# A change to a kernel

A Trainium2 kernel in raw Bass. Each change is traced through the code before it is run; then its result is given, and at the end why.

## The inputs

From the reference program:

~~~python
kernel_name = 'mk_adj_resnorm_d2_adj_r2_2f964a'
~~~

The reference program's inputs, by name, type and shape:

~~~text
x: float32 [4096, 128]
adj: float32 [4096, 4096]
L0_gnn_gat_W: float32 [3, 128, 128]
L0_gnn_gat_a: float32 [3, 256, 1]
L0_gnn_edge_Wih: float32 [384, 128]
L0_gnn_edge_Whh: float32 [384, 128]
L0_gnn_edge_bih: float32 [384]
L0_gnn_edge_bhh: float32 [384]
L0_gnn_node_Wih: float32 [384, 128]
L0_gnn_node_Whh: float32 [384, 128]
L0_gnn_node_bih: float32 [384]
L0_gnn_node_bhh: float32 [384]
L1_gnn_W_proj: float32 [128, 128]
L1_gnn_b_proj: float32 [128]
L1_gnn_W_gcn: float32 [128, 128]
L1_gnn_b_gcn: float32 [128]
~~~

## The kernel

This version passes the check below. Parts that the changes do not touch are left out, as marked.

~~~python
import math
from contextlib import ExitStack
import concourse.bass as bass
from concourse import mybir
ALU = mybir.AluOpType
ACT = mybir.ActivationFunctionType
AX_X = mybir.AxisListType.X
F32 = mybir.dt.float32
F32R = mybir.dt.float32r
BF16 = mybir.dt.bfloat16
I32 = mybir.dt.int32
P = 128
N = 4096
H = 128
HEADS = 3
NB = N // P
CHUNK = 4
CW = CHUNK * P
NCHUNK = NB // CHUNK
GRP = 8
NGRP = NB // GRP
QUARTER = N // 4
PIECE = 4
PW = PIECE * CW
NPIECE = NB // PIECE
# ... lines 26 to 34 left out
ROWS = 32
LEVELS = 10
SPAN = 151.0
TOP = 80.0
# ... lines 39 to 46 left out
LOWEST = -3.0e38
# ... lines 48 to 65 left out
def piece_of(n):
    if n < len(FIRST):
        return FIRST[n]
    c, g = divmod(n, NPIECE)
# ... lines 70 to 75 left out
def load_piece(engine, dram, pieces, loaded, n):
    c, g = piece_of(n)
    engine.dma_start(pieces[:, n % RING, :, :], dram["adj_c"][c, :, g * PIECE:(g + 1) * PIECE, :]).then_inc(loaded[n % RING], 16)
def loads_of(n):
    return 16 * sum((m >= BY_TILE) + (m in X_WITH) for m in range(n % RING, n + 1, RING))
def wait_piece(engine, loaded, tile_loaded, cleared, n):
    c, g = piece_of(n)
    if n < BY_TILE:
        for j in range(PIECE):
# ... lines 85 to 95 left out
def tables_in(ring):
    flat = ring[:, :, :, :].rearrange("p s k n -> p s (k n)")
    at = 0
# ... lines 99 to 101 left out
        words, at = flat[:, 0, at:at + n], at + n
# ... lines 103 to 108 left out
    tables["minus_e"] = view({"t": NB, "h": NE})
    tables["top_col"], tables["back_col"] = view({"a": 1}), view({"a": 1})
    tables["parts"] = flat[:, RING - 1, 0:NB * HEADS * LINES // 2].bitcast(BF16).rearrange("p (t h q) -> p t h q", h=HEADS, q=LINES)
    return tables
def last_ns_in(ring):
    c = NCHUNK - 1
    return ring[:, SUMS_SLOT + c // PIECE, c % PIECE, :]
def support_phase(nc, sem, dram, keep):
    w_ready, x_t_ready, const_ready = sem("a_w"), sem("a_x_t"), sem("a_const")
    exps, parts_made, small = sem("a_exps"), sem("a_parts"), sem("a_small")
    loaded = [sem(f"a_loaded{s}") for s in range(RING)]
    tile_loaded = [[sem(f"a_tile_loaded{n}{j}") for j in range(PIECE)] for n in range(BY_TILE)]
# ... lines 121 to 127 left out
    with ExitStack() as ctx:
# ... lines 129 to 153 left out
        x_sb, uv_parts, ident, off_diag, ones, mask = (keep[k] for k in ("x_sb", "uv_parts", "ident", "off_diag", "ones", "mask"))
        e_cols, levels = keep["e_cols"], keep["levels"]
        table, base, top_col, back_col, lev, ref, dist, value, value_parts, one_hot, parts, minus_e = (
            keep["tables"][k] for k in ("table", "base", "top_col", "back_col", "lev", "ref", "dist", "value", "value_parts", "one_hot",
                                        "parts", "minus_e"))
        offsets, index = levels[:, 0:LEVELS], levels[:, 2 * LEVELS:3 * LEVELS]
        part = [uv_parts[:, :, 1 + k * NUV:1 + (k + 1) * NUV] for k in range(NPART)]
        def load_x(engine, n):
            g = piece_of(n)[1]
            engine.dma_start(x_sb[:, g * PIECE:(g + 1) * PIECE, :], dram["x_p"][:, g * PIECE:(g + 1) * PIECE, :]).then_inc(loaded[n % RING], 16)
        def sync_program(sp):
            for n in range(NPIECES):
# ... lines 166 to 174 left out
                else:
                    for j in range(PIECE):
                        sp.dma_start(pieces[:, n, j, :], dram["adj_c"][c, :, g * PIECE + j, :]).then_inc(tile_loaded[n][j], 16)
# ... lines 178 to 190 left out
        def scalar_program(act):
            def count_below(n):
# ... lines 193 to 195 left out
                nc.scalar.activation(signs[:, :], pieces[:, n % RING, :, :].rearrange("p k n -> p (k n)"), ACT.Relu, scale=-1.0, saturate=False,
# ... lines 197 to 214 left out
            for j in range(PIECE):
# ... lines 216 to 223 left out
            for n in range(NPIECES):
                count_below(n)
                c, g = divmod(n, NPIECE)
# ... lines 227 to 235 left out
            act.wait_ge(small, 13)
            nc.scalar.activation(value[:, :, :], dist[:, :, :], ACT.Exp, bias=top_col[:, :]).then_inc(exps, 1)
            act.wait_ge(e_kept, 3)
            nc.scalar.mul(minus_e[:, :, :], keep["e_cols"][:, :, :], -1.0).then_inc(exps, 1)
# ... lines 240 to 242 left out
        def vector_program(dve):
            nc.vector.memset(uv_parts[:, :, :], 0.0).then_inc(filled, 1)
            nc.vector.memset(ones[:, :], 1.0).then_inc(filled, 1)
# ... lines 246 to 248 left out
            def make_mask(n):
                c, g = piece_of(n)
                wait_piece(dve, loaded, tile_loaded, cleared, n)
                nc.vector.tensor_scalar(mask[:, c, g * PIECE:(g + 1) * PIECE, :], pieces[:, n % RING, :, :], 0.0, None, ALU.is_gt, saturate=False
                                        ).then_inc(masked, 1)
            def cut(tiles):
                n = tiles.stop - tiles.start
                nc.vector.tensor_tensor(one_hot[:, tiles, :, :], lev[:, tiles, :].unsqueeze(3).broadcast_to([P, n, HEADS, LEVELS]),
                                        index.unsqueeze(1).unsqueeze(1).broadcast_to([P, n, HEADS, LEVELS]), ALU.is_equal
# ... lines 258 to 291 left out
            for k in range(NPART):
                nc.vector.tensor_copy(part[k], uv[:, :, :]).then_inc(split, 1)
                dve.wait_ge(split, 2 * k + 1)
                if k < NPART - 1:
                    nc.vector.tensor_tensor(uv[:, :, :], uv[:, :, :], part[k], ALU.subtract).then_inc(split, 1)
                    dve.wait_ge(split, 2 * k + 2)
            for n in range(MASKS_FIRST, NPIECES):
                make_mask(n)
                c, g = divmod(n, NPIECE)
# ... lines 301 to 308 left out
            dve.wait_ge(flag_step, 2)
            nc.vector.tensor_scalar(ends[:, 1:2], low[:, :], -1.0, None, ALU.mult).then_inc(top_set, 1)
            dve.wait_ge(signed, NPIECES)
            nc.vector.tensor_reduce(below[:, :], below_zero[:, :], AX_X, ALU.add).then_inc(flag_step, 1)
            dve.wait_ge(topped, 1)
            nc.vector.tensor_reduce(found[:, 1:3, :], end_ps[0:1, 0:2 * P].rearrange("p (w q j) -> p w j q", w=2, j=ROWS), AX_X, ALU.max
                                    ).then_inc(top_set, 1)
            dve.wait_ge(top_set, 2)
            nc.vector.tensor_tensor(found[:, 0, :], found[:, 1, :], found[:, 2, :], ALU.add).then_inc(flag_step, 1)
            dve.wait_ge(flag_step, 4)
            nc.vector.tensor_tensor(held[:, :, :], found[:, :, 0:NE], limits[:, :, :], ALU.is_le).then_inc(flag_step, 1)
            dve.wait_ge(flag_step, 5)
            nc.vector.tensor_reduce(all_held[:, :], held[:, :, :].rearrange("p w j -> p (w j)"), AX_X, ALU.add).then_inc(flag_step, 1)
            dve.wait_ge(e_turned, NCHUNK)
            for b in range(2):
                nc.vector.tensor_copy(keep["e_cols"][:, b * NB // 2:(b + 1) * NB // 2, :],
                                      e_turns[b][:, :].rearrange("p (t j) -> p t j", j=ROWS)[:, :, 0:NE]).then_inc(e_kept, 1)
            dve.wait_ge(topped, 2)
            nc.vector.tensor_copy(keep["e_max"][:, :], end_ps[:, 2 * P:2 * P + NE]).then_inc(e_kept, 1)
            dve.wait_ge(e_kept, 3)
            dve.wait_ge(ns_done, NPIECES - NPIECE + LAST_EARLY + 1)
            dve.wait_ge(signed, NPIECES)
            e = keep["e_cols"][:, :, 1:NE]
            top = keep["e_max"][:, 1:NE].unsqueeze(1).broadcast_to([P, NB, HEADS])
            nc.vector.memset(parts[:, :, :, NPART * LEVELS:LINES], 0.0).then_inc(parts_made, 1)
            for j in range(2):
                nc.vector.tensor_tensor(table[:, j, :, :], offsets.unsqueeze(1).broadcast_to([P, HEADS, LEVELS]),
# ... lines 336 to 342 stand in the diff
            dve.wait_ge(small, 8)
            nc.vector.tensor_scalar(lev[:, :, :], lev[:, :, :], ROUND, None, ALU.add).then_inc(small, 1)
            dve.wait_ge(small, 9)
            nc.vector.tensor_scalar(lev[:, :, :], lev[:, :, :], -ROUND, 0.0, ALU.add, ALU.max).then_inc(small, 1)
            dve.wait_ge(small, 10)
            nc.vector.tensor_scalar(ref[:, :, :], lev[:, :, :], -SPAN, None, ALU.mult).then_inc(small, 1)
            dve.wait_ge(small, 11)
            nc.vector.tensor_tensor(ref[:, :, :], ref[:, :, :], top, ALU.add).then_inc(small, 1)
            dve.wait_ge(small, 12)
            nc.vector.tensor_tensor(dist[:, :, :], e, ref[:, :, :], ALU.subtract).then_inc(small, 1)
            halves = [slice(0, NB // 2), slice(NB // 2, NB)]
            cut(halves[0])
            cut(halves[1])
            dve.wait_ge(exps, 1)
            for s in range(NPART):
                nc.vector.tensor_copy(value_parts[:, s, :, :], value[:, :, :]).then_inc(small, 1)
                dve.wait_ge(small, 14 + 2 * s)
                if s < NPART - 1:
                    nc.vector.tensor_tensor(value[:, :, :], value[:, :, :], value_parts[:, s, :, :], ALU.subtract).then_inc(small, 1)
                    dve.wait_ge(small, 15 + 2 * s)
            dve.wait_ge(totals, 1)
            nc.vector.tensor_scalar(safe[:, 0:1], e_ps[0:1, 3 * P:3 * P + 1], 0.0, None, ALU.is_le).then_inc(flag_step, 1)
            nc.vector.tensor_scalar(safe[:, 1:2], all_held[:, :], 3.0 * NE, None, ALU.is_ge).then_inc(flag_step, 1)
            dve.wait_ge(flag_step, 8)
            nc.vector.tensor_tensor(keep["flags"][0:1, 0:1], safe[:, 0:1], safe[:, 1:2], ALU.mult).then_inc(flag_step, 1)
            nc.vector.tensor_copy(keep["flags"][0:1, 1:2], held[0:1, 1, 0:1]).then_inc(flag_step, 1)
            dve.wait_ge(parts_made, 3)
            for tiles in halves:
                n = tiles.stop - tiles.start
                for s in range(NPART):
                    nc.vector.tensor_tensor(parts[:, tiles, :, s * LEVELS:(s + 1) * LEVELS], one_hot[:, tiles, :, :],
                                            value_parts[:, s, tiles, :].unsqueeze(3).broadcast_to([P, n, HEADS, LEVELS]), ALU.mult
                                            ).then_inc(parts_made, 1)
        def tensor_program(pe):
            def ns_products(n, first=0, end=PIECE):
# ... lines 378 to 383 left out
                for j in range(first, end):
                    if n < BY_TILE:
                        pe.wait_ge(tile_loaded[n][j], 16)
                    mm = nc.tensor.matmul(ns_ps[c % 2][:, :], x_sb[:, g * PIECE + j, :], pieces[:, n % RING, j, :], start=at == 0 and j == 0,
                                          stop=at == NPIECE - 1 and j == PIECE - 1)
                if end == PIECE:
                    mm.then_inc(ns_done, 1)
            def pos_products(c, first=0, end=NPIECE):
# ... lines 392 to 396 left out
                for i in range(first * PIECE, end * PIECE):
                    q, k = i % CHUNK, (i // PIECE if c < 2 else piece_of(NPIECE * c + i // PIECE)[1]) * PIECE + i % PIECE
# ... lines 399 to 411 left out
            def turn_e(c):
                pe.wait_ge(e_made, c + 1)
                b, at = divmod(c, CHUNK)
# ... lines 415 to 419 left out
            for n in range(UV_AFTER + 1):
# ... lines 421 to 423 left out
                if n == NPIECE - 4:
                    pe.wait_ge(w_ready, 32)
                    for h in range(HEADS):
                        last = nc.tensor.matmul(w6_ps[:, 2 * h:2 * h + 2], w_t[:, h, :], a_sb[:, h, :], start=True, stop=True)
                    last.then_inc(folded, 1)
            pe.wait_ge(folded_out, 2)
            pe.wait_ge(x_t_ready, 16 * NCHUNK)
            for c in range(NCHUNK):
                q = c % CHUNK
                last = nc.tensor.matmul(pos_ps[c // CHUNK][q * ROWS:(q + 1) * ROWS, :], w6[:, :], x_t[:, c * CW:(c + 1) * CW], start=True, stop=True)
            last.then_inc(uv_t_done, 1)
# ... lines 435 to 437 left out
            for b in range(2):
                for r in range(CHUNK):
                    last = nc.tensor.transpose((uv_ps, end_ps)[b][:, r * P:(r + 1) * P], prod_sb[b][:, r * P:(r + 1) * P], ident[:, :])
            last.then_inc(uv_done, 1)
# ... lines 442 to 479 left out
            nc.tensor.matmul(e_ps[0:1, 3 * P:3 * P + 1], below[:, :], ones[:, :], start=True, stop=True).then_inc(totals, 1)
            ns_products(at + 2)
        def tensor_last(pe):
            b, g = (NCHUNK - 1) % 2, piece_of(NPIECES - 1)[1]
            wait_piece(pe, loaded, tile_loaded, cleared, NPIECES - 1)
            for j in range(PIECE):
                mm = nc.tensor.matmul(ns_ps[b][:, :], x_sb[:, g * PIECE + j, :], pieces[:, (NPIECES - 1) % RING, j, :], start=False, stop=j == PIECE - 1)
# ... lines 487 to 497 left out
def signed_scores_phase(nc, sem, dram, keep):
# ... lines 499 to 504 left out
    with ExitStack() as ctx:
# ... lines 506 to 561 left out
        def _(pe):
            pe.sem_inc(mask_free, 2)
            pe.wait_ge(sel_loaded, 16)
            with pe.Fori(0, NCHUNK // 2) as i:
                for b in range(2):
                    c = 2 * i + b
                    pe.wait_ge(products_out, 2 * (c + 1))
                    for g in range(NGRP):
                        pe.wait_ge(masked, NGRP * c + g + 1)
                        for j in range(GRP):
                            k = g * GRP + j
                            cols = slice(j * P, (j + 1) * P)
                            first, last = k == 0, k == NB - 1
                            nc.tensor.matmul(pos_ps[b][0:NST, :].rearrange("p (r n) -> p r n", n=P), uv_parts[:, k, 0:NST],
                                             pos[g % 2][:, :, cols], start=first, stop=last)
                            mm = nc.tensor.matmul(neg_ps[b][0:NST, :].rearrange("p (r n) -> p r n", n=P), uv_parts[:, k, 0:NST],
                                                  neg[g % 2][:, :, cols], start=first, stop=last)
# ... lines 579 to 602 left out
SLOTS = 3
LEAD = 3
S_SLOTS = LEAD + 1
# ... lines 606 to 611 left out
    before = (b - 1) % parities
    return u + NUNIT - max(v for v in range(NUNIT) if slot_of(v, before) == slot_of(u, b))
def signed_attention_phase(nc, sem, dram, keep):
    tag, sets = "s", 1
    ahead = max(S_SLOTS, *(1 + units_since(u, b, sets) for u in range(SLOTS) for b in range(sets)))
# ... lines 617 to 626 left out
    with ExitStack() as ctx:
# ... lines 628 to 630 left out
        bias = [m.sb(f"{tag}bias{b}", [P, N], BF16) for b in range(sets)]
# ... lines 632 to 647 left out
        def _(sp):
# ... lines 649 to 652 left out
            def load_cols(t):
                for k in range(COLS):
                    sp.wait_ge(scaled, NUNIT // COLS * (COLS * t + k - 1) + ahead)
# ... lines 656 to 664 left out
        def _(pool):
            per_tile = 8
            pool.wait_ge(diag_made, 1)
            with pool.Fori(0, NB // sets) as i:
                for b in range(sets):
                    t = sets * i + b
                    pool.wait_ge(bias_made, per_tile * (t + 1))
                    for buf in (bias[b], bias_neg):
# ... lines 673 to 675 left out
        def _(act):
# ... lines 677 to 679 left out
            def make_bias(t, b, more=True):
                for k in range(4):
                    piece = slice(k * QUARTER, (k + 1) * QUARTER)
# ... lines 683 to 685 left out
                    sign = bias_neg[:, piece]
# ... lines 687 to 692 left out
                    nc.scalar.activation(bias[b][:, piece], sign, ACT.Copy, bias=NEG_INF, scale=-NEG_INF).then_inc(bias_made, 1)
                    act.wait_ge(bias_made, 8 * t + 2 * k + 1)
                    nc.scalar.activation(sign, sign, ACT.Copy, bias=NEG_INF, scale=NEG_INF).then_inc(bias_made, 1)
            def make_exps(t, b):
                for h in range(HEADS):
# ... lines 698 to 700 left out
                    nc.scalar.activation(q[b][:, h, :], q[b][:, h, :], ACT.Exp, bias=neg_max[:, b, h:h + 1],
                                         accum_out=den[:, bass.ds(t, 1), h]).then_inc(exps_done, 1)
            def store_y(t, s, i):
                act.wait_ge(multiplied, NUNIT * (t + 1) + ahead)
# ... lines 705 to 727 left out
        def _(dve):
            def logits(t, b, h):
# ... lines 730 to 733 left out
                ttr = nc.vector.tensor_tensor_reduce(q[b][:, h, :], bias[b][:, :], e_pos[:, h, :], 1.0, LOWEST,
# ... lines 735 to 744 left out
            def scale_units(t, b):
                for u in range(NUNIT):
# ... lines 747 to 752 left out
                    dve.wait_ge(multiplied, n - S_SLOTS + 1 + ahead)
                    a = cols[u // per % 2][:, (u % per) * UNIT * P:(u % per + 1) * UNIT * P]
                    a = a.rearrange("p (k r) -> p k r", r=P).unsqueeze(2).broadcast_to([P, UNIT, HEADS, P])
# ... lines 756 to 759 left out
            dve.sem_inc(scaled, ahead)
# ... lines 761 to 769 left out
        def _(pe):
            def transposes(t, b, u):
# ... lines 772 to 774 left out
                pe.wait_ge(scaled, NUNIT * t + u - units_since(u, b, sets) + 1 + ahead)
# ... lines 776 to 780 left out
            def products(t, b, y, u):
                pe.wait_ge(scaled, NUNIT * t + u + 1 + ahead)
# ... lines 783 to 788 left out
                for u in range(NUNIT):
                    if u < NUNIT - LEAD:
                        transposes(t, b, u + LEAD)
                    elif more:
                        transposes(t + 1, (b + 1) % sets, u + LEAD - NUNIT)
                    if u == 0:
                        pe.wait_ge(y_out, t + 1)
                    products(t, b, y, u)
            pe.sem_inc(transposed, NUNIT * sets)
            pe.sem_inc(multiplied, ahead)
            for u in range(LEAD):
                transposes(0, 0, u)
            with pe.Fori(0, NB // 2 - 1) as i:
                for y in range(2):
                    tile(2 * i + y, y % sets, y)
            tile(NB - 2, 0, 0)
            tile(NB - 1, 1 % sets, 1, more=False)
def load_small(nc, engine, dram, keep, diagonal=True):
    with nc.allow_non_contiguous_dma(reason="biases and the diagonal"):
        for j, k in enumerate(KINDS):
            for s, w in enumerate(("_bih", "_bhh")):
                engine.dma_start(keep["biases"][:, j, s, :], dram[k + w].rearrange("(g p) -> p g", p=P)
                                 ).then_inc(keep["small_loaded"], 16)
        if not diagonal:
            return
        engine.dma_start(keep["diag"][:, :], dram["adj"].rearrange("a b -> (a b)")[0:N * N:N + 1]
                         .rearrange("(t p) -> p t", p=P)).then_inc(keep["small_loaded"], 16)
# ... lines 816 to 821 stand in the diff
A_RING = 5
EARLY = 5
AT_FIRST = 2
SUMS_SLOT = 1
SHIFT_AT = (0, 22528)
PIECES_AT = SHIFT_AT[0] + 2 * HEADS * CW
TERMS_AT = PIECES_AT + A_RING * PW
Y_AT = SHIFT_AT[1] + 2 * HEADS * CW
ES_AT = NCHUNK * N - N
G_RING = 11
G_AT = (G_RING + 1) * PW
X1T_AT = G_RING * PW
H2T_AT = X1T_AT + 2 * CW
NEWTON = 3
ROOT_STEPS = 3 + 3 * NEWTON
ROOT_SEED = 1597463007.0
POOL_STEPS = 3 + 4 * NEWTON
ROOT_ON_ACT = NCHUNK - 1
READY = 3
W_SLOT, IN_SLOT = 3, 4
BUFFERS = ("edge_hid_n", "edge_r", "edge_z", "edge_n", "change", "both", "node_hid_n", "node_r",
           "node_z", "node_n", "mix")
BUFFER_SLOTS = (1, 2, 0)
END_PARTS = [(c, 0, CHUNK) for c in range(NCHUNK - 1)] + [(NCHUNK - 1, 0, CHUNK - 1), (NCHUNK - 1, CHUNK - 1, CHUNK)]
BIAS_FIRST = (len(END_PARTS) - 1,)
WEIGHT_LOADS = 8
CENTER_AT = (5, 10)
CENTER_KEPT_AT = (5, 20)
SCALED_BY_DVE = (NCHUNK - 2, NCHUNK - 1)
READS = ("z", "hid_n", "r")
def tail_programs(nc, sem, dram, keep, banks, m):
# ... lines 853 to 873 left out
    spare = ring[:, BUFFER_SLOTS[len(BUFFERS) // PIECE], len(BUFFERS) % PIECE, :]
# ... lines 875 to 877 left out
    buf = {name: ring[:, BUFFER_SLOTS[i // PIECE], i % PIECE, :] for i, name in enumerate(BUFFERS)}
# ... lines 879 to 899 left out
    def piece(u):
        return flat[:, u % G_RING * PW:(u % G_RING + 1) * PW]
# ... lines 902 to 916 left out
    def load_unit(sp, u):
        c, g = divmod(u, NPIECE)
        sp.dma_start(piece(u).rearrange("p (k n) -> p k n", n=CW), dram["adj_c"][c, :, g * PIECE:(g + 1) * PIECE, :]
                     ).then_inc(loaded[u % G_RING], 16)
    def square_a(dve, u):
        dve.wait_ge(loaded[u % G_RING], 16 * (u // G_RING + 1))
        nc.vector.scalar_tensor_tensor(piece(u), piece(u), 0.0, piece(u), ALU.max, ALU.mult).then_inc(squared_a, 1)
    def tanh(act, u):
        act.wait_ge(squared_a, u + 1)
        nc.scalar.activation(piece(u), piece(u), ACT.Tanh).then_inc(filtered, 1)
    def make_biases(dve):
# ... lines 928 to 935 left out
        nc.vector.tensor_scalar(center, ident[:, :], 1.0 / H, None, ALU.subtract).then_inc(bias_step, 1)
# ... lines 937 to 943 left out
    def pool_tail(pool):
        for c in range(NCHUNK):
# ... lines 946 to 960 left out
            if c not in SCALED_BY_DVE:
                pool.wait_ge(scaled, CHUNK * (c + 1))
                h = pre_h[c % 2].rearrange("p (r f) -> p r f", f=H)
                nc.gpsimd.tensor_tensor(h, h, b_proj.unsqueeze(1).broadcast_to([P, CHUNK, H]), ALU.add).then_inc(biased, 1)
# ... lines 965 to 980 left out
    def scalar_tail(act, es_take_out, es_out):
        def read_z(k, c):
# ... lines 983 to 986 left out
            nc.scalar.activation(z[k], gate_ps["z"][:, :], ACT.Tanh, bias=gate_bias[k]["z"], scale=0.5).then_inc(gates_read[k], 1)
        def read_hid(k, c):
            act.wait_ge(gates_made[k], 4 * c + 2)
            nc.scalar.activation(hid_n[k], gate_ps["hid_n"][:, :], ACT.Identity, bias=gate_bias[k]["hid_n"]).then_inc(gates_read[k], 1)
        def read_r(k, c):
            act.wait_ge(gates_made[k], 4 * c + 3)
            nc.scalar.activation(r[k], gate_ps["r"][:, :], ACT.Tanh, bias=gate_bias[k]["r"], scale=0.5).then_inc(gates_read[k], 1)
        def make_n(k, c):
# ... lines 995 to 997 left out
            nc.scalar.activation(n[k], hid_n[k], ACT.Tanh, bias=gate_bias[k]["in_n"]).then_inc(n_made[k], 1)
        def scale_h(c):
# ... lines 1000 to 1003 left out
            for q in range(CHUNK):
                t = CHUNK * c + q
                nc.scalar.activation(pre_h[c % 2][:, q * P:(q + 1) * P], h_ps[c % 2][:, q * P:(q + 1) * P], ACT.Identity,
                                     scale=root[:, t:t + 1]).then_inc(scaled, 1)
# ... lines 1008 to 1053 left out
        for u in range(NPIECE, NPIECES):
            tanh(act, u)
            c, g = divmod(u, NPIECE)
# ... lines 1057 to 1063 left out
    def vector_tail(dve):
# ... lines 1065 to 1081 left out
        def weigh_n(k, c):
# ... lines 1083 to 1086 left out
            nc.vector.scalar_tensor_tensor(out, z[k], 1.0, n[k], ALU.subtract, ALU.mult).then_inc(cell_step[k], 1)
        def make_y(c):
# ... lines 1089 to 1098 left out
            nc.vector.tensor_tensor(both, mix, change, ALU.subtract).then_inc(cells, 1)
# ... lines 1100 to 1114 left out
        def normalize(tiles, out, roots, sem_out):
            for t in range(tiles.start, tiles.stop):
                nc.vector.tensor_scalar(x1[:, t, :], x1[:, t, :], out[:, t, 0:1], roots[:, t:t + 1], ALU.subtract, ALU.mult).then_inc(sem_out, 1)
# ... lines 1118 to 1122 left out
        def add_x1(i):
# ... lines 1124 to 1127 left out
            if i not in BIAS_FIRST:
                out = with_bias[:, 0:n * H].rearrange("p (r f) -> p r f", f=H)
                nc.vector.tensor_tensor(out, source, b_gcn.unsqueeze(1).broadcast_to([P, n, H]), ALU.add).then_inc(y2_step, 1)
# ... lines 1131 to 1181 left out
        for u in range(NPIECE, NPIECES):
            square_a(dve, u)
            c, g = divmod(u, NPIECE)
# ... lines 1185 to 1197 left out
    def tensor_tail(pe, combine, es_out):
# ... lines 1199 to 1226 left out
        def graph(u, i, q=0, end=CHUNK, tiles=range(PIECE)):
            c, g = divmod(u, NPIECE)
# ... lines 1229 to 1238 left out
            for j in tiles:
                k = g * PIECE + j
                mm = nc.tensor.matmul(f_ps[i % len(f_ps)][:, q * P:end * P], g_all[:, k, :], piece(u)[:, j * CW + q * P:j * CW + end * P],
                                      start=k == 0, stop=k == NB - 1)
            if tiles.stop == PIECE:
# ... lines 1244 to 1286 left out
        for u in range(2, end * NPIECE):
            c, g = divmod(u, NPIECE)
# ... lines 1289 to 1291 left out
        last = len(END_PARTS) - 1
# ... lines 1293 to 1296 left out
        bias_first(last)
        for u in range(end * NPIECE, NPIECES):
            graph(u, last, CHUNK - 1, CHUNK)
            if u == end * NPIECE + 1:
                feed(end)
        feed(last)
    return load_weights, load_in, load_diag, load_unit, square_a, make_biases, center_weights, keep_center, sync_tail, pool_tail, scalar_tail, vector_tail, tensor_tail
def on_dve(k):
    return 1 if k in (2, 4) or (k >= 12 and k % 2 == 0) else 2
def middle_phase(nc, sem, dram, keep):
    sums_done, sums_out, turned, step, shift_exps, move_exps, gaps_made, shifts_made, shifts_turned, shifts_out = (
        sem("l_" + n) for n in ("sums_done", "sums_out", "turned", "step", "shift_exps", "move_exps", "gaps_made", "shifts_made",
# ... lines 1309 to 1311 left out
    shift_loaded = [sem("q_shift_loaded0"), sem("q_shift_loaded1")]
    parts_made, minus_e_made = sem("a_parts"), sem("a_exps")
    w_ready, cleared, gaps_dve, gaps_act, exped, terms, terms_used, y_scaled, es_done, es_out = (
        sem("q_" + n) for n in ("w", "cleared", "gaps_dve", "gaps_act", "exped", "terms", "terms_used", "y_scaled", "es_done",
                                "es_out"))
    with ExitStack() as ctx:
        m = Mem(nc, ctx)
        mask, e_cols, e_max, ident, levels = (keep[k] for k in ("mask", "e_cols", "e_max", "ident", "levels"))
        x_sb, off_diag, es, ones = (keep[k] for k in ("x_sb", "off_diag", "es", "ones"))
        gat_w = m.sb("t_gat_w", [P, HEADS, H])
        table, base, back_col, parts, minus_e = (keep["tables"][k] for k in ("table", "base", "back_col", "parts", "minus_e"))
        sums_sb = [keep["ring"][:, SUMS_SLOT + g // PIECE, g % PIECE, :] for g in range(NGROUP)]
# ... lines 1324 to 1332 left out
        def place(at, n):
            return flat[:, at:at + n]
        def last_group(c):
            return (HEADS * (c + 1) - 1) // STRIPS
        def freed(at, n):
            return last_group((at + n - 1) // N) + 1
        def piece_at(n):
            return PIECES_AT + n % A_RING * PW
        def piece(n):
            return place(piece_at(n), PW).rearrange("p (k n) -> p k n", n=CW)
        def term_at(n):
            return TERMS_AT + n % T_SLOTS * HEADS * CW
        def term(n):
            return place(term_at(n), HEADS * CW).rearrange("p (h n) -> p h n", n=CW)
        def shift_of(c):
            return place(SHIFT_AT[c % 2], 2 * HEADS * CW).rearrange("p (h w n) -> p w h n", w=2, n=CW)
        def y_sb(c):
            return place(Y_AT, HEADS * CW).rearrange("p (h n) -> p h n", n=CW)
# ... lines 1351 to 1354 left out
        (load_weights, load_in, load_diag, load_unit, square_a, make_biases, center_weights, keep_center, sync_tail, pool_tail, scalar_tail, vector_tail,
         tensor_tail) = tail_programs(
            nc, sem, dram, keep, y_ps[0] + [rows_ps] + y_ps[1] + [es_ps], m)
        def sync_program(sp):
            def load_shift(c):
                for g in range(last_group(c - 1) + 1 if c else 0, last_group(c) + 1):
                    sp.wait_ge(stored[g % 2], 16 * (g // 2 + 1))
                sp.dma_start(place(SHIFT_AT[c % 2], 2 * HEADS * CW),
                             dram["shifts"][HEADS * c:HEADS * (c + 1), :, :].rearrange("u a n -> (u a n)").partition_broadcast(P)
                             ).then_inc(shift_loaded[c % 2], 16)
            sp.wait_ge(sem("a_ns_done"), NPIECES)
            sp.wait_ge(sem("a_masked"), NPIECES)
            sp.wait_ge(sem("a_signed"), NPIECES)
            sp.wait_ge(parts_made, 9)
            sp.wait_ge(minus_e_made, 2)
            sp.dma_start(gat_w[:, :, :], dram["gat_W"]).then_inc(w_ready, 16)
            load_small(nc, sp, dram, keep, diagonal=False)
            load_weights(sp)
            for n in range(NPIECES):
                if n == 2:
                    load_shift(0)
                c, g = divmod(n, NPIECE)
                if n >= A_RING:
                    sp.wait_ge(terms, PIECE * (n - A_RING + 1))
                else:
                    sp.wait_ge(sums_done, freed(piece_at(n), PW))
                sp.dma_start(piece(n), dram["adj_c"][c, :, g * PIECE:(g + 1) * PIECE, :]).then_inc(loaded[n % A_RING], 16)
# ... lines 1382 to 1388 stand in the diff
            sp.wait_ge(sums_done, NGROUP)
# ... lines 1390 to 1396 stand in the diff
                    sp.wait_ge(terms, PIECE * (last + 1))
                load_unit(sp, u)
            sp.wait_ge(terms_used, NB * NCHUNK)
            sp.wait_ge(y_scaled, HEADS * NCHUNK)
            for c in range(2):
                load_diag(sp, c)
            sync_tail(sp)
        def gpsimd_program(pool):
            for c in range(NCHUNK):
                n = NPIECE * c + c
                pool.wait_ge(loaded[n % A_RING], 16 * (n // A_RING + 1))
                for r in range(CHUNK):
                    one = piece(n)[:, r, r * P:(r + 1) * P]
                    nc.gpsimd.tensor_tensor(one, one, off_diag[:, :], ALU.mult).then_inc(cleared, 1)
            pool_tail(pool)
        def scalar_program(act):
            def take_out(c):
                act.wait_ge(sums_done, c + 1)
                nc.scalar.copy(sums_sb[c], sums_ps[c % 2][:, :]).then_inc(sums_out, 1)
            def gap_exps(c):
                act.wait_ge(step, STEPS * c + 5)
                if c:
                    act.wait_ge(step, STEPS * (c - 1) + 7)
                nc.scalar.activation(shift_exp[:, :, :, :], gaps[:, :, :, :], ACT.Exp, scale=0.5).then_inc(shift_exps, 1)
            def move_exps_of(c):
                act.wait_ge(step, STEPS * c + 11)
                nc.scalar.activation(moved[:, :, :], moved[:, :, :], ACT.Exp, bias=back_col[:, :]).then_inc(move_exps, 1)
            def rows_out(c):
                act.wait_ge(shifts_turned, c + 1)
                nc.scalar.copy(shift_rows[:, c, :], rows_ps[0:2 * STRIPS * CHUNK, 0:P]).then_inc(shifts_out, 1)
                act.wait_ge(shifts_out, c + 1)
                if c >= 2:
                    act.wait_ge(stored[c % 2], 16 * (c // 2))
                act.dma_start(dram["shifts"][STRIPS * c:STRIPS * (c + 1), :, :].rearrange("u a n -> (u a) n"), shift_rows[:, c, :]).then_inc(stored[c % 2], 16)
# ... lines 1431 to 1437 stand in the diff
                if n >= T_SLOTS:
# ... lines 1439 to 1452 stand in the diff
                take_out(g)
                if 1 <= g <= AT_FIRST:
                    gap_exps(g - 1)
# ... lines 1456 to 1466 stand in the diff
                if c + AT_FIRST < NGROUP:
                    if k == 21:
                        gap_exps(c + AT_FIRST)
                    if k == 25:
                        move_exps_of(c + AT_FIRST)
                    if k == 30:
                        rows_out(c + AT_FIRST)
                if n // NB and n % NB == 12:
                    es_take_out(n // NB - 1)
                if (c, k) == CENTER_KEPT_AT:
                    keep_center(act, rows_ps)
            scalar_tail(act, es_take_out, es_out)
        def vector_program(dve):
            def chain_levels(c):
                n = STEPS * c
                dve.wait_ge(turned, c + 1)
                flat_sums, flat_ranks = (t[:, :, :, :].rearrange("p t u l -> p (t u) l") for t in (sums, ranks))
                nc.vector.tensor_reduce(flat_sums, turned_ps[min(c, 1)][:, :, :].rearrange("p t (u q) -> p (t u) q", q=LINES)[:, :, 0:NPART * LEVELS]
                                        .rearrange("p t (s l) -> p t l s", l=LEVELS), AX_X, ALU.add).then_inc(step, 1)
                dve.wait_ge(step, n + 1)
                nc.vector.scalar_tensor_tensor(flat_ranks, flat_sums, 0.0, weight.unsqueeze(1).broadcast_to([P, CHUNK * STRIPS, LEVELS]),
                                               ALU.is_gt, ALU.mult).then_inc(step, 1)
                dve.wait_ge(step, n + 2)
                nc.vector.tensor_reduce(rank[:, :, :], ranks[:, :, :, :], AX_X, ALU.max).then_inc(step, 1)
                dve.wait_ge(step, n + 3)
                nc.vector.scalar_tensor_tensor(mid_shift[:, :, :], rank[:, :, :], SPAN,
                                               bases[:, heads_of(c)].unsqueeze(1).broadcast_to([P, CHUNK, STRIPS]), ALU.mult, ALU.add
                                               ).then_inc(step, 1)
                dve.wait_ge(step, n + 4)
                nc.vector.tensor_tensor(gaps[:, :, :, :], middle[:, heads_of(c), :].unsqueeze(1).broadcast_to([P, CHUNK, STRIPS, LEVELS]),
                                        mid_shift[:, :, :].unsqueeze(3).broadcast_to([P, CHUNK, STRIPS, LEVELS]), ALU.subtract
# ... lines 1498 to 1500 left out
            def chain_shift(c):
# ... lines 1502 to 1508 left out
                nc.vector.tensor_reduce(den[:, :, :], ranks[:, :, :, :], AX_X, ALU.add).then_inc(step, 1)
                dve.wait_ge(step, n + 8)
                nc.vector.tensor_scalar(den[:, :, :], den[:, :, :], TINY, None, ALU.max).then_inc(step, 1)
                dve.wait_ge(step, n + 9)
                nc.vector.tensor_scalar(log_den[:, :, :], den[:, :, :].bitcast(I32), LOG_STEP, LOG_ZERO + MARGIN - TOP, ALU.mult, ALU.add
                                        ).then_inc(step, 1)
                dve.wait_ge(step, n + 10)
                if c >= 2:
                    dve.wait_ge(shifts_turned, c - 1)
                nc.vector.tensor_tensor(shift, mid_shift[:, :, :], log_den[:, :, :], ALU.add).then_inc(shifts_made, 1)
                dve.wait_ge(shifts_made, 2 * c + 1)
                nc.vector.tensor_tensor(moved[:, :, :], mid_shift[:, :, :], shift, ALU.subtract).then_inc(step, 1)
            def chain_den(c):
                n, out = STEPS * c, shifts[c % 2]
                dve.wait_ge(move_exps, c + 1)
                nc.vector.tensor_tensor(den[:, :, :], den[:, :, :], moved[:, :, :], ALU.mult).then_inc(step, 1)
                dve.wait_ge(step, n + 12)
                nc.vector.tensor_scalar(den[:, :, :], den[:, :, :], float(HEADS), None, ALU.mult).then_inc(step, 1)
                dve.wait_ge(step, n + STEPS)
                nc.vector.reciprocal(out[:, :, 1, :].rearrange("p u t -> p t u"), den[:, :, :]).then_inc(shifts_made, 1)
            def scale_y(c):
                if c:
                    dve.wait_ge(es_done, c)
                else:
                    dve.wait_ge(sums_done, freed(Y_AT, HEADS * CW))
                dve.wait_ge(terms_used, NB * (c + 1))
# ... lines 1535 to 1552 stand in the diff
                at = NPIECE * c + g
                dve.wait_ge(exped, n + 1)
                if g == c:
                    dve.wait_ge(cleared, CHUNK * (c + 1))
# ... lines 1557 to 1575 stand in the diff
                        chain_levels(c + AT_FIRST)
                    if k == 22:
                        chain_shift(c + AT_FIRST)
                    if k == 26:
                        chain_den(c + AT_FIRST)
                if n // NB and n % NB == AHEAD:
                    scale_y(n // NB - 1)
            square_a(dve, 0)
            scale_y(NCHUNK - 1)
            vector_tail(dve)
        def tensor_program(pe):
            def turn_sums(c):
                pe.wait_ge(sums_out, c + 1)
                if c >= 2:
                    pe.wait_ge(step, STEPS * (c - 1) + 1)
                if c > AT_FIRST:
                    pe.wait_ge(es_out, c - AT_FIRST)
                for r in range(CHUNK):
                    mm = nc.tensor.transpose(turned_ps[min(c, 1)][:, r, :], sums_sb[c][:, r * P:(r + 1) * P], ident[:, :])
                mm.then_inc(turned, 1)
            def turn_shifts(c):
                pe.wait_ge(shifts_made, 2 * (c + 1))
                if c:
                    pe.wait_ge(shifts_out, c)
                nc.tensor.transpose(rows_ps[0:2 * STRIPS * CHUNK, 0:P], shifts[c % 2][:, :, :, :].rearrange("p u w t -> p (u w t)"),
                                    ident[:, :]).then_inc(shifts_turned, 1)
            def combine(c):
                pe.wait_ge(y_scaled, HEADS * (c + 1))
# ... lines 1604 to 1609 left out
            def level_sums(g):
                if g >= 2:
                    pe.wait_ge(sums_out, g - 1)
                for k in range(NB):
                    if g == 0 and k in (0, NB // 2):
                        pe.wait_ge(parts_made, 6 if k == 0 else 9)
                    for s in range(STRIPS):
                        c, h = divmod(STRIPS * g + s, HEADS)
# ... lines 1618 to 1623 left out
                mm.then_inc(sums_done, 1)
# ... lines 1625 to 1628 left out
            for c in range(NCHUNK):
# ... lines 1630 to 1634 left out
                for k in range(NB):
                    n = NB * c + k
                    pe.wait_ge(terms, n + 1)
                    for h in range(HEADS):
                        mm = nc.tensor.matmul(y_ps[c % 2][h][:, :], x_sb[:, k, :], term(n)[:, h, :], start=k == 0, stop=k == NB - 1)
                    mm.then_inc(terms_used, 1)
# ... lines 1641 to 1717 left out
def gate_phase(nc, sem, dram, keep):
# ... lines 1719 to 1724 left out
    with ExitStack() as ctx:
# ... lines 1726 to 1792 left out
        def _(act):
            def read_gates(k, c):
                made = gates_made[k]
                act.wait_ge(made, 4 * c + 1)
                nc.scalar.activation(hid_n[k][:, :], ps[k]["hid_n"][:, :], ACT.Identity, bias=gate_bias[k]["hid_n"]).then_inc(gates_read[k], 1)
                for j, (g, out) in enumerate((("r", r), ("z", z))):
                    act.wait_ge(made, 4 * c + 2 + j)
                    nc.scalar.activation(out[k][:, :], ps[k][g][:, :], ACT.Tanh, bias=gate_bias[k][g], scale=0.5).then_inc(gates_read[k], 1)
            def make_n(k, c):
                act.wait_ge(pre_step[k], 2 * (c + 1))
                nc.scalar.activation(n[k][:, :], pre[k][:, :], ACT.Tanh, bias=gate_bias[k]["in_n"]).then_inc(n_made[k], 1)
# ... lines 1804 to 1824 left out
        def _(dve):
# ... lines 1826 to 1832 left out
            def make_cell(k, c, b):
                out, step = cell[k][:, :], cell_step[k]
                dve.wait_ge(n_made[k], c + 1)
                nc.vector.tensor_tensor(out, x_t[b][:, :], n[k][:, :], ALU.subtract).then_inc(step, 1)
# ... lines 1837 to 1847 left out
            def center(c):
# ... lines 1849 to 1855 left out
                nc.vector.tensor_tensor(y, y, mu.unsqueeze(2).broadcast_to([P, CHUNK, H]), ALU.subtract).then_inc(centered, 1)
# ... lines 1857 to 1881 left out
    stage(0, 0, 0, before=False, after=True, long_before=False)
    stage(1, 1, 0, before=True, after=True, long_before=False)
# ... lines 1884 to 1887 left out
def norm_phase(nc, sem, dram, keep):
# ... lines 1889 to 1891 left out
    with ExitStack() as ctx:
# ... lines 1893 to 1903 left out
        def _(sp):
            sp.dma_start(w_proj[:, :], dram["W_proj"]).then_inc(w_loaded, 16)
            sp.dma_start(w_gcn[:, :], dram["W_gcn"]).then_inc(w_loaded, 16)
            sp.dma_start(b_proj[:, :], dram["b_proj"].unsqueeze(1)).then_inc(w_loaded, 16)
# ... lines 1908 to 1910 left out
        def _(dve):
            dve.wait_ge(keep["squared"], NB + 1)
            inverse_roots(nc, dve, var[:, :], root[:, :], keep["square_sums"][:, :], var_made, rooted)
            def finish_x(c):
                rows = slice(c * CHUNK, (c + 1) * CHUNK)
                nc.vector.tensor_tensor(x1[:, rows, :], x1[:, rows, :], root[:, rows].unsqueeze(2).broadcast_to([P, CHUNK, H]),
# ... lines 1917 to 1927 left out
        def _(act):
# ... lines 1929 to 1931 left out
            for c in range(NCHUNK + 1):
                if c < NCHUNK:
                    act.wait_ge(projected, c + 1)
                    nc.scalar.activation(h2_t[c % 2][:, :], h2_ps[c % 2][:, :], ACT.Tanh, bias=b_proj[:, :]).then_inc(activated, 1)
# ... lines 1936 to 1981 left out
def graph_phase(nc, sem, dram, keep, source):
# ... lines 1983 to 1990 left out
    with ExitStack() as ctx:
# ... lines 1992 to 2004 left out
        def _(sp):
            sp.dma_start(b_gcn[:, :], dram["b_gcn"].unsqueeze(1)).then_inc(b_loaded, 16)
# ... lines 2007 to 2025 left out
        def _(dve):
# ... lines 2027 to 2031 left out
            def add_x1(c, b):
# ... lines 2033 to 2042 left out
                nc.vector.tensor_tensor(y, y, mu.unsqueeze(2).broadcast_to([P, CHUNK, H]), ALU.subtract).then_inc(centered, 1)
            def finish(part, first, end):
# ... lines 2045 to 2047 left out
                for c in range(first, end):
                    rows = slice(c * CHUNK, (c + 1) * CHUNK)
                    nc.vector.tensor_tensor(y2[:, rows, :], y2[:, rows, :], root[:, rows].unsqueeze(2).broadcast_to([P, CHUNK, H]),
# ... lines 2051 to 2063 left out
        def _(act):
# ... lines 2065 to 2067 left out
            def relu(c, b):
                act.wait_ge(products, NGRP * (c + 1))
                act.wait_ge(turned, c + 1)
                nc.scalar.activation(feat_t[b][:, :], f_ps[b][:, :], ACT.Relu, bias=b_gcn[:, :]).then_inc(relu_done, 1)
# ... lines 2072 to 2193 left out
def build(nc, dram):
    with ExitStack() as top:
# ... lines 2196 to 2201 left out
        keep = {
            "ident": m.sb("ident", [P, P]),
            "off_diag": m.sb("off_diag", [P, P]),
            "ones": m.sb("ones", [P, 1]),
# ... lines 2206 to 2216 left out
            "e_cols": m.sb("e_cols", [P, NB, NE]),
# ... lines 2218 to 2220 left out
        with ExitStack() as ahead:
            keep["mask"] = Mem(nc, ahead).sb("mask", [P, NCHUNK, NB, CW], F8)
            keep["flat"] = keep["mask"][:, :, :, :].rearrange("p c k n -> p (c k n)").bitcast(F32)
            ring = ahead.enter_context(ExitStack())
            keep["ring"] = Mem(nc, ring).sb("pieces", [P, RING, PIECE, CW])
            keep["tables"] = tables_in(keep["ring"])
            fast = support_phase(nc, sem, dram, keep)
            with nc.If(fast):
                keep["es"] = keep["flat"][:, ES_AT:ES_AT + N]
                middle_phase(nc, sem, dram, keep)
                ahead.close()
        spare.extend(sems[name] for name in sorted(sems) if name.startswith(("l_", "q_", "h_")))
        with nc.Else():
            nc.all_engine_barrier()
            with ExitStack() as last:
                keep["tag"] = "s_"
                ml = Mem(nc, last, keep["tag"])
# ... lines 2238 to 2242 left out
                with ExitStack() as ahead:
                    keep["first_a_t"] = Mem(nc, ahead, keep["tag"]).sb("first_a_t", [P, CHUNK, N])
# ... lines 2245 to 2255 left out
def host_constants():
# ... lines 2257 to 2272 left out
    levels = np.broadcast_to(levels, (P, levels.size))
# ... lines 2274 to 2310 left out
~~~

## The check

Each version is built for the chip and then run in the instruction-level simulator with its race detector on. The run must end, and the outputs must be finite and agree with the reference within bounds. A version can fail by a data race, a semaphore race, a deadlock, NaN or inf, wrong values, a read of memory that it has not written, or a refusal by the build. The simulator fills memory that was never written with NaN and refuses most reads of bytes that still belong to an earlier tile. The race detector takes semaphore waits and drains, with what follows from them, as order. Queue order serves between TensorE's matmuls and transposes, except in the row-tile case below; on another engine it does not order a compute instruction's write after an earlier compute instruction's read, whatever the distance. It also counts as data races, when nothing orders them, two engines on one PSUM bank and 32-partition quadrant, reads included; two matmuls from different row tiles of one tiling mode into one bank and quadrant; and two Pool instructions in which different Q7 cores both read or both write the same 16 partitions, the cores being counted from each operand's start partition. A wait on an engine's compute instruction covers its earlier compute instructions. Most reads of SBUF or PSUM bytes last written under another tensor's name are refused, padding included.

## Change 1, to the kernel above

~~~diff
--- before.py
+++ after.py
@@ -336,7 +336,7 @@
                                         keep["e_max"][:, 1:NE].unsqueeze(2).broadcast_to([P, HEADS, LEVELS]), ALU.add).then_inc(small, 1)
                 nc.vector.tensor_scalar(base[:, j, :], keep["e_max"][:, 1:NE], -SPAN * LEVELS, None, ALU.add).then_inc(small, 1)
             nc.vector.memset(top_col[:, :], TOP).then_inc(small, 1)
-            nc.vector.memset(back_col[:, :], MARGIN - TOP).then_inc(small, 1)
+            nc.vector.memset(back_col[:, :], MARGIN - TOP - 1.0).then_inc(small, 1)
             nc.vector.tensor_tensor(dist[:, :, :], top, e, ALU.subtract).then_inc(small, 1)
             dve.wait_ge(small, 7)
             nc.vector.tensor_scalar(lev[:, :, :], dist[:, :, :], 1.0 / SPAN, -0.5, ALU.mult, ALU.add).then_inc(small, 1)
@@ -816,6 +816,7 @@
 STEPS = 13
 LOG_STEP, LOG_ZERO = math.log(2.0) / (1 << 23), -127.0 * math.log(2.0) + 0.03
 MARGIN = 1.0
+LARGEST = 3.0e38
 ROUND = 12582912.0
 T_SLOTS = 6
 AHEAD = 3
@@ -1382,7 +1383,7 @@
                 if g == 5 and c + 1 < NCHUNK:
                     if c:
                         sp.wait_ge(y_scaled, HEADS * c)
-                        sp.wait_ge(gaps_act, NB * c)
+                        sp.wait_ge(exped, NB * c)
                     else:
                         sp.wait_ge(sums_done, freed(SHIFT_AT[1], 2 * HEADS * CW))
                     load_shift(c + 1)
@@ -1390,7 +1391,7 @@
             for c in range(2):
                 load_in(sp, c)
             sp.wait_ge(y_scaled, HEADS * (NCHUNK - 1))
-            sp.wait_ge(gaps_act, NB * (NCHUNK - 1))
+            sp.wait_ge(exped, NB * (NCHUNK - 1))
             for u in range(READY):
                 last = max((n for n in range(NPIECES) if piece_at(n) < (u + 1) * PW and u * PW < piece_at(n) + PW), default=-1)
                 if last >= 0:
@@ -1431,7 +1432,7 @@
             def es_take_out(c):
                 act.wait_ge(es_done, c + 1)
                 nc.scalar.copy(es[:, c * CW:(c + 1) * CW], es_ps[:, :]).then_inc(es_out, 1)
-            def gap(n):
+            def exp(n):
                 c, k = divmod(n, NB)
                 if k == 0:
                     act.wait_ge(shift_loaded[c % 2], 16 * (c // 2 + 1))
@@ -1439,14 +1440,9 @@
                     act.wait_ge(terms_used, n - T_SLOTS + 1)
                 else:
                     act.wait_ge(sums_done, freed(term_at(n), HEADS * CW))
-                for h in range(on_dve(k), HEADS):
-                    last = nc.scalar.activation(term(n)[:, h, :], shift_of(c)[:, 0, h, :], ACT.Relu, bias=minus_e[:, k, 1 + h:2 + h])
-                last.then_inc(gaps_act, 1)
-            def exp(n):
-                act.wait_ge(gaps_dve, n + 1)
-                act.wait_ge(gaps_act, n + 1)
-                t = place(term_at(n), HEADS * CW)
-                nc.scalar.activation(t, t, ACT.Exp, bias=ones[:, :], scale=-1.0).then_inc(exped, 1)
+                for h in range(HEADS):
+                    last = nc.scalar.activation(term(n)[:, h, :], shift_of(c)[:, 0, h, :], ACT.Exp, bias=e_cols[:, k, 1 + h:2 + h], scale=-1.0)
+                last.then_inc(exped, 1)
             for g in range(EARLY - 1):
                 if 2 <= g <= AT_FIRST + 1:
                     rows_out(g - 2)
@@ -1456,11 +1452,8 @@
                     move_exps_of(g - 1)
             taken = {1: EARLY - 1, 10: EARLY}
             act.wait_ge(minus_e_made, 2)
-            gap(0)
             for n in range(NB * NCHUNK):
                 c, k = divmod(n, NB)
-                if n + 1 < NB * NCHUNK:
-                    gap(n + 1)
                 exp(n)
                 if n in taken:
                     take_out(taken[n])
@@ -1535,18 +1528,6 @@
                 for h in range(HEADS):
                     nc.vector.tensor_tensor(y_sb(c)[:, h, :], y_ps[c % 2][h][:, :], shift_of(c)[:, 1, h, :], ALU.mult
                                             ).then_inc(y_scaled, 1)
-            def gap(n):
-                c, k = divmod(n, NB)
-                if k == 0:
-                    dve.wait_ge(shift_loaded[c % 2], 16 * (c // 2 + 1))
-                if n >= T_SLOTS:
-                    dve.wait_ge(terms_used, n - T_SLOTS + 1)
-                else:
-                    dve.wait_ge(sums_done, freed(term_at(n), HEADS * CW))
-                for h in range(on_dve(k)):
-                    last = nc.vector.tensor_scalar(term(n)[:, h, :], shift_of(c)[:, 0, h, :], e_cols[:, k, 1 + h:2 + h], 0.0,
-                                                   ALU.subtract, ALU.max)
-                last.then_inc(gaps_dve, 1)
             def make_terms(n):
                 c, k = divmod(n, NB)
                 g = k // PIECE
@@ -1557,19 +1538,15 @@
                 else:
                     dve.wait_ge(loaded[at % A_RING], 16 * (at // A_RING + 1))
                 a = piece(at)[:, k % PIECE, :].unsqueeze(1).broadcast_to([P, HEADS, CW])
-                nc.vector.tensor_tensor(term(n), term(n), a, ALU.mult).then_inc(terms, 1)
+                nc.vector.scalar_tensor_tensor(term(n), term(n), LARGEST, a, ALU.min, ALU.mult).then_inc(terms, 1)
             for c in range(AT_FIRST):
                 chain_levels(c)
                 chain_shift(c)
                 chain_den(c)
             dve.wait_ge(keep["small_loaded"], 16 * 4)
             make_biases(dve)
-            for n in range(AHEAD):
-                gap(n)
             for n in range(NB * NCHUNK):
                 c, k = divmod(n, NB)
-                if n + AHEAD < NB * NCHUNK:
-                    gap(n + AHEAD)
                 make_terms(n)
                 if c + AT_FIRST < NGROUP:
                     if k == 18:
~~~

### Trace

1. Hunks in order.
 - `back_col` memset goes from `MARGIN - TOP` (-79) to `MARGIN - TOP - 1.0` (-80).
 - New constant `LARGEST = 3.0e38`.
 - SP's two waits move from `gaps_act` to `exped`, with the same counts.
 - ACT's `gap` is merged into `exp`: three `ACT.Exp` writes into `term(n)[:, h, :]`, with bias `e_cols[:, k, 1+h:2+h]` and scale -1.
 - ACT's loop loses `gap(0)` and `gap(n + 1)`.
 - DVE's `gap` is removed, with its waits on `shift_loaded`, `terms_used` and `sums_done`.
 - `make_terms` becomes `scalar_tensor_tensor(term, term, LARGEST, a, ALU.min, ALU.mult)`.
 - DVE's loops lose their `gap` calls.

2. Does the arithmetic stay consistent? The old term was exp(1 - max(shift - e, 0)), which on neighbours with shift >= e is e^1·exp(e - shift). The new term is exp(e - shift), smaller by e. The denominator is `den` times exp(`moved` + `back_col`), and `back_col` falls by exactly 1, so the denominator is smaller by e too. The ratio stands. `log_den` keeps `LOG_ZERO + MARGIN - TOP`, so `shift` is unchanged and neighbours still have e - shift around -1 or lower. The only printed reader of `back_col` is `move_exps_of`. Numerator and denominator scale alike.

3. What happens to non-neighbours without the ReLU? There e may exceed shift by any amount. Above about 88.7 the Exp gives +inf, which is stored in `term(n)`. `make_terms` then takes min(inf, 3e38) = 3e38 and multiplies by `a` = 0, giving 0 with no 0·inf. 3e38 is below the fp32 maximum, so the immediate is finite. Neighbours are never clamped. Negative adjacency values would make `safe[:, 0:1]` zero and `flags[0]` with it. The diagonal is zeroed on Pool, and `make_terms` keeps its `cleared` wait. Could the passing inf itself be objected to? That depends on how far e spreads in the data, which is not printed; `SPAN` and `LEVELS` show that a wide spread was provided for. The required finiteness is that of the outputs, and the inf does not survive the min. This remains the chief numerical risk.

4. Is the new DVE operand form legal? `square_a` uses the same order, `scalar_tensor_tensor(out, in0, 0.0, in1, ALU.max, ALU.mult)`, so this one computes min(term, LARGEST)·a. Shapes are [P, 3, 512] for `term(n)` and a broadcast `a` of the same shape; a broadcast in1 already occurs in `chain_levels` with `weight`. Both inputs are SBUF, start at partition 0, and out equals in0 elementwise. Legal.

5. Is ACT's new operand legal and written? `e_cols[:, k, 1+h:2+h]` is [P, 1] in SBUF. The Trainium skill's ScalarE page allows a per-partition pointer bias, applied together with the scale before the function. DVE wrote `e_cols` before `e_kept` reached 3, and ACT ran `act.wait_ge(e_kept, 3)` before making `minus_e`. The tensor is the same `keep["e_cols"]`. So bytes and name are in order.

6. Slot reuse in `term`. At n = 0 to 5 `exp(n)` waits `sums_done` >= `freed(...)`. TERMS_AT = 3072 + 5·2048 = 13312; slot 5 ends at 22528, in mask chunk 5 (22527 // 4096 = 5). At n = 6 it waits `terms_used` >= 1, so PE has finished n = 0, and PE had waited on `terms` >= 1, hence DVE's write is ordered too. At n = 100 it waits 95, covering n = 94, which shares slot 4. At n = 255 it waits 250, covering n = 249, slot 3. No write lands on a live slot.

7. DVE lost its own `terms_used` and `sums_done` waits; are its writes still ordered? `make_terms(n)` waits `exped` >= n + 1, and ACT passed those waits before raising it. The increment sits on `last`, the third activation, whose completion covers the two earlier ones. The order follows through `exped`.

8. DVE also lost `shift_loaded`, while `scale_y(c)` still reads `shift_of(c)[:, 1, h, :]`. For c = 0 it runs after `make_terms(35)`; DVE had waited `exped` >= 1, and ACT's exp(0) had waited `shift_loaded[0]` >= 16. For c = 7 exp(224) waits `shift_loaded[1]` >= 16·4, and the last `scale_y` follows `make_terms(255)`. The load is seen through ACT.

9. SP overwriting a shift buffer. `load_shift(c + 1)` reuses the slot of chunk c - 1. At c = 1, `y_scaled` >= 3 covers DVE's reads of chunk 0, and `exped` >= 32 covers ACT's n = 0 to 31. At c = 6 the waits are 18 and 192, covering chunk 5. The final wait, `exped` >= 224, covers chunk 6, the last user of SHIFT_AT[0] (words 0 to 3071), before `load_unit` writes words 0 to 6143; the piece slots there still wait on `terms`. Chunk 7 sits at 22528 and is covered later by `terms_used` >= 256 and `y_scaled` >= 24. Complete, since DVE no longer reads row 0 of the shifts.

10. Could a cycle arise? ACT exp(n) needs PE for n - 6; DVE needs ACT for n; PE needs DVE for n. ACT previously needed n + 1's slot before exp(n), so each of ACT's own waits is later or weaker. At c = 1 SP reaches piece 13, waiting `terms` >= 36, then `scale_y(0)`, done by DVE after n = 35; neither depends on chunk 2. `load_shift(2)` needs groups up to 2, stored by `rows_out(2)` at k = 30 of chunk 0. `load_shift(7)` needs group 5, stored in chunk 3. The `take_out(4)` at n = 1 and `take_out(5)` at n = 10 keep their places. No cycle in the printed lines.

11. PSUM order. PE's waits for reusing `y_ps` are partly left out, but PE's `terms` wait still reaches ACT's program up to exp(n), and ACT's `take_out` calls precede the same later exps as before. No PSUM access was added.

12. Leftovers: `gaps_dve` and `gaps_act` are still created; no printed line waits on them now. `minus_e` is written but unread, which does no harm. Whether an unseen line still waits on them cannot be settled here.

13. Weighing. No certain fault was found. The riskiest new access is the unclamped Exp, which may store inf; it is closed by `ALU.min` with `LARGEST` before the multiply by zero. The removed DVE waits are closed by `dve.wait_ge(exped, n + 1)`. The forecast is a pass, with an inf on the way as the chief alternative.

Verdict before the run: it passes the check (chance of passing: 76 in 100).

### Result

The version produced NaN or inf.

~~~text
NonfiniteError: dt.float32@mask_set:[[32768, 128], [1, 512]]_acted has 1995 nonfinite elements, 3.04412841796875%
~~~

## Why change 1 failed

Another version passed the same check. Against the failing version (the hunks that bear on the fault; 5 others are left out):

~~~diff
--- before.py
+++ after.py
@@ -816,10 +816,9 @@
 STEPS = 13
 LOG_STEP, LOG_ZERO = math.log(2.0) / (1 << 23), -127.0 * math.log(2.0) + 0.03
 MARGIN = 1.0
-LARGEST = 3.0e38
 ROUND = 12582912.0
 T_SLOTS = 6
-AHEAD = 3
+AHEAD = 4
 A_RING = 5
 EARLY = 5
 AT_FIRST = 2
@@ -1440,9 +1439,14 @@
                     act.wait_ge(terms_used, n - T_SLOTS + 1)
                 else:
                     act.wait_ge(sums_done, freed(term_at(n), HEADS * CW))
-                for h in range(HEADS):
-                    last = nc.scalar.activation(term(n)[:, h, :], shift_of(c)[:, 0, h, :], ACT.Exp, bias=e_cols[:, k, 1 + h:2 + h], scale=-1.0)
-                last.then_inc(exped, 1)
+                for h in range(on_dve(k), HEADS):
+                    last = nc.scalar.activation(term(n)[:, h, :], shift_of(c)[:, 0, h, :], ACT.Relu, bias=minus_e[:, k, 1 + h:2 + h])
+                last.then_inc(gaps_act, 1)
+            def exp(n):
+                act.wait_ge(gaps_dve, n + 2)
+                act.wait_ge(gaps_act, n + 2)
+                t = place(term_at(n), 2 * HEADS * CW)
+                nc.scalar.activation(t, t, ACT.Exp, bias=ones[:, :], scale=-1.0).then_inc(exped, 2)
             for g in range(EARLY - 1):
                 if 2 <= g <= AT_FIRST + 1:
                     rows_out(g - 2)
@@ -1528,26 +1537,44 @@
                 for h in range(HEADS):
                     nc.vector.tensor_tensor(y_sb(c)[:, h, :], y_ps[c % 2][h][:, :], shift_of(c)[:, 1, h, :], ALU.mult
                                             ).then_inc(y_scaled, 1)
+            def gap(n):
+                c, k = divmod(n, NB)
+                if k == 0:
+                    dve.wait_ge(shift_loaded[c % 2], 16 * (c // 2 + 1))
+                if n >= T_SLOTS:
+                    dve.wait_ge(terms_used, n - T_SLOTS + 1)
+                else:
+                    dve.wait_ge(sums_done, freed(term_at(n), HEADS * CW))
+                for h in range(on_dve(k)):
+                    last = nc.vector.tensor_scalar(term(n)[:, h, :], shift_of(c)[:, 0, h, :], e_cols[:, k, 1 + h:2 + h], 0.0,
+                                                   ALU.subtract, ALU.max)
+                last.then_inc(gaps_dve, 1)
             def make_terms(n):
                 c, k = divmod(n, NB)
                 g = k // PIECE
                 at = NPIECE * c + g
-                dve.wait_ge(exped, n + 1)
+                dve.wait_ge(exped, n + 2)
                 if g == c:
                     dve.wait_ge(cleared, CHUNK * (c + 1))
                 else:
                     dve.wait_ge(loaded[at % A_RING], 16 * (at // A_RING + 1))
-                a = piece(at)[:, k % PIECE, :].unsqueeze(1).broadcast_to([P, HEADS, CW])
-                nc.vector.scalar_tensor_tensor(term(n), term(n), LARGEST, a, ALU.min, ALU.mult).then_inc(terms, 1)
+                a = piece(at)[:, k % PIECE:k % PIECE + 2, :].unsqueeze(2).broadcast_to([P, 2, HEADS, CW])
+                two = place(term_at(n), 2 * HEADS * CW).rearrange("p (k h n) -> p k h n", h=HEADS, n=CW)
+                nc.vector.tensor_tensor(two, two, a, ALU.mult).then_inc(terms, 2)
             for c in range(AT_FIRST):
                 chain_levels(c)
                 chain_shift(c)
                 chain_den(c)
             dve.wait_ge(keep["small_loaded"], 16 * 4)
             make_biases(dve)
+            for n in range(AHEAD):
+                gap(n)
             for n in range(NB * NCHUNK):
                 c, k = divmod(n, NB)
-                make_terms(n)
+                if n % 2 == 0:
+                    for ahead in range(n + AHEAD, min(n + AHEAD + 2, NB * NCHUNK)):
+                        gap(ahead)
+                    make_terms(n)
                 if c + AT_FIRST < NGROUP:
                     if k == 18:
                         chain_levels(c + AT_FIRST)
~~~

The rule comes from the message, which refuses an on-chip tensor and not an output: an infinity that an activation makes on the way fails the run, even if no output holds it. The refused tensor is a 128 by 512 fp32 view of the `mask_set` bytes, suffix `_acted`. That fits one head's `term(n)[:, h, :]`, which `nc.scalar.activation(term(n)[:, h, :], shift_of(c)[:, 0, h, :], ACT.Exp, bias=e_cols[:, k, 1 + h:2 + h], scale=-1.0)` writes. 1995 of 65536 is 3.044 percent, as printed; chunk, tile and head are not named.

Exp is taken for every pair, before the adjacency selects neighbours. Where a non-neighbour's e exceeds the shift by more than about 88.7, exp(e - shift) overflows fp32. `LARGEST` with `ALU.min` acts only in the later Vector instruction, after the infinite tile was stored.

The repair restores `ACT.Relu` on ScalarE and `ALU.subtract, ALU.max` with 0.0 on DVE. The exponent is then 1 - max(shift - e, 0), so no term exceeds about e. That cures the overflow at its source.

By the code's arithmetic a chip would be unharmed: min(inf, 3e38) times a zero adjacency entry is 0. So likely only the checker objects. This was not run.

The trace in hindsight. Step 3 went wrong. It derived the overflow, "the Exp gives +inf, which is stored in `term(n)`", then dismissed it with "The required finiteness is that of the outputs". That was assumed: the check asks for finite outputs, but it also lists "NaN or inf" as a failure without limiting it to outputs. Step 13 repeated the error by closing the access with `ALU.min`, a later instruction on another engine.

The size of the spread needed no unseen data to be suspected. `SPAN = 151.0` with `LEVELS = 10`, the exponent split by level in `support_phase`, and the removed `0.0, ALU.subtract, ALU.max` all show a kernel built for differences far beyond 88.7. `LARGEST` itself shows that the change expected overflow.

The recounted numbers of steps 6, 8, 9 and 10 agree with the code: 13312 and 22528, the wait of 95 at n = 100, `make_terms(35)`, `terms` >= 36 at piece 13. The trace named no second fault.

To carry over. When a change moves a clamp from before an Exp to after it, bound the exponent over every element computed, those later multiplied by zero included. A check that refuses infinity on the way is not satisfied by a later min.
